# Cross-attention loop: query split done in four pieces between probability tiles on GpSimd, ScalarE copy moved ahead of the exponential, and an extra semaphore step before output stores

A Trainium2 kernel in raw Bass, reviewed for correctness before it was run.

## The reference

~~~python
import numpy as np
import jax
import jax.numpy as jnp
def _softmax(x, axis=-1):
    return jax.nn.softmax(x, axis=axis)
def _gelu(x):
    return jax.nn.gelu(x, approximate=True)
def _silu(x):
    return jax.nn.silu(x)
def _sigmoid(x):
    return jax.nn.sigmoid(x)
def _layernorm(x, axis=-1, eps=1e-05):
    m = jnp.mean(x, axis=axis, keepdims=True)
    v = jnp.var(x, axis=axis, keepdims=True)
    return (x - m) / jnp.sqrt(v + eps)
def _scatter_add(tgt, idx, src, axis=0):
    return tgt.at[idx].add(src)
def _segment_sum(src, seg, n):
    return jax.ops.segment_sum(src, seg, n)
kernel_name = 'mk_xattn_ffn_d1_seqx_r4_b41011'
def setup_inputs(seed: int=0):
    np.random.seed(seed)
    _w = jnp.asarray
    def _rec_inputs():
        import jax
        import jax.numpy as jnp
        _rk = jax.random.key(seed)
        x = -0.0005207 + 1.001 * jax.random.normal(jax.random.fold_in(_rk, 1), (16, 100, 1024), jnp.float32)
        _lenS = 100 - jax.random.randint(jax.random.fold_in(_rk, 7), (16,), 0, max(1, 100 // 4) + 1, jnp.int32)
        _lenS2 = 361 - jax.random.randint(jax.random.fold_in(_rk, 8), (16,), 0, max(1, 361 // 4) + 1, jnp.int32)
        _ctx_4096P = jax.random.normal(jax.random.fold_in(_rk, 11), (16, 16, 1024), jnp.float32)
        _ctx_4096c = jax.random.dirichlet(jax.random.fold_in(_rk, 511), 0.3 * jnp.ones((16,), jnp.float32), (16, 361))
        _ctx_4096t = jnp.einsum('bsk,bkd->bsd', _ctx_4096c, _ctx_4096P)
        _ctx_4096t = _ctx_4096t * jax.lax.rsqrt(jnp.mean(jnp.square(_ctx_4096t)) + 1e-12) * 0.953939
        ctx_4096 = -0.00010331 + 0.999899 * (_ctx_4096t + 0.3 * jax.random.normal(jax.random.fold_in(_rk, 611), (16, 361, 1024), jnp.float32))
        return (x, ctx_4096)
    x, ctx_4096 = _rec_inputs()
    def _L0_xattn_setup():
        import jax, jax.numpy as jnp
        import numpy as np
        import math
        HIDDEN = 1024
        N_HEADS = 32
        HEAD_DIM = 128
        N_KV_HEADS = 4
        N_GROUPS = N_HEADS // N_KV_HEADS
        key = jax.random.key(seed)
        ks = jax.random.split(key, 6)
        B, NL, S = (8, 64, 1024)
        latents = jax.random.normal(ks[0], (B, NL, HIDDEN), dtype=jnp.float32)
        context = jax.random.normal(ks[1], (B, S, HIDDEN), dtype=jnp.float32)
        scale = 1.0 / math.sqrt(HIDDEN)
        Wq = jax.random.normal(ks[2], (HIDDEN, N_HEADS * HEAD_DIM), dtype=jnp.float32) * scale
        Wk = jax.random.normal(ks[3], (HIDDEN, N_KV_HEADS * HEAD_DIM), dtype=jnp.float32) * scale
        Wv = jax.random.normal(ks[4], (HIDDEN, N_KV_HEADS * HEAD_DIM), dtype=jnp.float32) * scale
        Wo = jax.random.normal(ks[5], (N_HEADS * HEAD_DIM, HIDDEN), dtype=jnp.float32) * scale
        return {'latents': latents, 'context': context, 'Wq': Wq, 'Wk': Wk, 'Wv': Wv, 'Wo': Wo}
    _L0_xattn_all = _L0_xattn_setup()
    _L0_xattn_in = {k: v for k, v in _L0_xattn_all.items() if k in ('Wq', 'Wk', 'Wv', 'Wo')}
    del _L0_xattn_all
    def _L0_ffn_setup():
        import jax, jax.numpy as jnp
        import numpy as np
        DIM = 1024
        INTER = 3584
        SPARSITY = 64
        RANK = 16
        key = jax.random.key(seed)
        ks = jax.random.split(key, 5)
        B, T = (64, 1)
        x = jax.random.normal(ks[0], (B, T, DIM), dtype=jnp.float32)
        c1_w = jax.random.normal(ks[1], (RANK, DIM), dtype=jnp.float32) * (1.0 / np.sqrt(DIM))
        c2_w = jax.random.normal(ks[2], (INTER, RANK), dtype=jnp.float32) * (1.0 / np.sqrt(RANK))
        w1 = jax.random.normal(ks[3], (INTER, DIM), dtype=jnp.float32) * (1.0 / np.sqrt(DIM))
        w2t = jax.random.normal(ks[4], (INTER, DIM), dtype=jnp.float32) * (1.0 / np.sqrt(INTER))
        return {'x': x, 'c1_w': c1_w, 'c2_w': c2_w, 'w1': w1, 'w2t': w2t}
    _L0_ffn_all = _L0_ffn_setup()
    _L0_ffn_in = {k: v for k, v in _L0_ffn_all.items() if k in ('c1_w', 'c2_w', 'w1', 'w2t')}
    del _L0_ffn_all
    return {'x': x, 'ctx_4096': ctx_4096, 'L0_xattn_Wq': _L0_xattn_in['Wq'], 'L0_xattn_Wk': _L0_xattn_in['Wk'], 'L0_xattn_Wv': _L0_xattn_in['Wv'], 'L0_xattn_Wo': _L0_xattn_in['Wo'], 'L0_ffn_c1_w': _L0_ffn_in['c1_w'], 'L0_ffn_c2_w': _L0_ffn_in['c2_w'], 'L0_ffn_w1': _L0_ffn_in['w1'], 'L0_ffn_w2t': _L0_ffn_in['w2t']}
def reference(x, ctx_4096, L0_xattn_Wq, L0_xattn_Wk, L0_xattn_Wv, L0_xattn_Wo, L0_ffn_c1_w, L0_ffn_c2_w, L0_ffn_w1, L0_ffn_w2t):
    import jax
    import jax.numpy as jnp
    def _L0_xattn_ref(latents, context, Wq, Wk, Wv, Wo):
        import jax, jax.numpy as jnp
        import numpy as np
        import math
        HIDDEN = 1024
        N_HEADS = 32
        HEAD_DIM = 128
        N_KV_HEADS = 4
        N_GROUPS = N_HEADS // N_KV_HEADS
        b, q_len, _ = latents.shape
        kv_len = q_len + context.shape[1]
        hidden_states = jnp.concatenate([context, latents], axis=1)
        q = (latents @ Wq).reshape(b, q_len, N_KV_HEADS, N_GROUPS, HEAD_DIM)
        k = (hidden_states @ Wk).reshape(b, kv_len, N_KV_HEADS, HEAD_DIM)
        v = (hidden_states @ Wv).reshape(b, kv_len, N_KV_HEADS, HEAD_DIM)
        scale = 1.0 / math.sqrt(HEAD_DIM)
        scores = jnp.einsum('bqhgd,bkhd->bhgqk', q, k) * scale
        attn = jax.nn.softmax(scores.astype(jnp.float32), axis=-1).astype(q.dtype)
        out = jnp.einsum('bhgqk,bkhd->bqhgd', attn, v)
        out = out.reshape(b, q_len, N_HEADS * HEAD_DIM)
        return out @ Wo
    def _L0_ffn_ref(x, c1_w, c2_w, w1, w2t):
        import jax, jax.numpy as jnp
        import numpy as np
        DIM = 1024
        INTER = 3584
        SPARSITY = 64
        RANK = 16
        B, T, M = x.shape
        xf = x.reshape(B * T, M)
        inter = xf @ c1_w.T @ c2_w.T
        n_blocks = INTER // SPARSITY
        blk = inter.reshape(B * T, n_blocks, SPARSITY)
        idx = jnp.argmax(blk, axis=-1) + jnp.arange(0, INTER, SPARSITY)
        w1_g = w1[idx]
        w2_g = w2t[idx]
        h = jax.nn.relu(jnp.einsum('bkm,bm->bk', w1_g, xf))
        out = jnp.einsum('bk,bkm->bm', h, w2_g)
        return out.reshape(B, T, M)
    x = x + _L0_xattn_ref(_layernorm(x, axis=-1), ctx_4096, L0_xattn_Wq, L0_xattn_Wk, L0_xattn_Wv, L0_xattn_Wo)
    x = x + _L0_ffn_ref(_layernorm(x, axis=-1), L0_ffn_c1_w, L0_ffn_c2_w, L0_ffn_w1, L0_ffn_w2t)
    return x
_drawn_inputs = setup_inputs
def setup_inputs(seed=0):
    import zlib
    import numpy as np
    out = dict(_drawn_inputs(seed))
    spreads = {}
    factors = {}
    for name, (base, spread) in spreads.items():
        noise = np.random.default_rng([zlib.crc32(name.encode()), seed]).standard_normal(out[name].shape)
        drawn = base * np.exp(spread * noise) if base else spread * noise
        out[name] = jnp.asarray(drawn.astype(out[name].dtype))
    for name, factor in factors.items():
        out[name] = (out[name] * factor).astype(out[name].dtype)
    return out
~~~

## The kernel before

This version passed the check below.

Parts that the change does not touch are left out, as marked.

~~~python
from contextlib import ExitStack
import concourse.bass as bass
from concourse import mybir
ALU = mybir.AluOpType
ACT = mybir.ActivationFunctionType
AX = mybir.AxisListType
F32 = mybir.dt.float32
F32R = mybir.dt.float32r
BF16 = mybir.dt.bfloat16
P = 128
EPS = 1e-5
PAIRS = ((0, 0), (0, 1), (1, 0))
def product(pe, out, left, right, chunks):
    for c in range(chunks):
        for a, b in PAIRS:
            last = pe.matmul(out, left(a, c), right(b, c),
                             start=(c == 0 and (a, b) == PAIRS[0]),
                             stop=(c == chunks - 1 and (a, b) == PAIRS[-1]))
    return last
def make_identity(nc, ident, ident_bf, made):
    with nc.Block() as block:
        @block.gpsimd
# ... lines 23 to 29 left out
def split_kv_weights(nc, sem, sources, wkv):
# ... lines 31 to 33 left out
    with ExitStack() as mem:
        raw = mem.enter_context(nc.sbuf_tensor("kvw_raw", [P, 2, chunks, width], F32))
# ... lines 36 to 41 left out
        def _(act):
            for w in range(2):
                act.wait_ge(landed[w], 16)
                act.activation(wkv[:, w, 0], raw[:, w], ACT.Copy).then_inc(high, 1)
        @block.vector
        def _(dve):
            for w in range(2):
                dve.wait_ge(high, w + 1)
                dve.tensor_tensor(wkv[:, w, 1], raw[:, w], wkv[:, w, 0].bitcast(F32),
                                  ALU.subtract).then_inc(low, 1)
def normalise(nc, sem, name, source, xt, ident):
    batches, rows, hidden = source.shape
# ... lines 54 to 58 left out
    high, low = sem(name + "_high"), sem(name + "_low")
    waited = sem(name + "_waited")
    STEPS = 7
    with ExitStack() as mem:
        def sb(n, shape, dt=F32):
            return mem.enter_context(nc.sbuf_tensor(f"{name}_{n}", shape, dt))
# ... lines 65 to 69 left out
        turned_ps = [mem.enter_context(nc.psum_tensor(f"{name}_ps{i}", [P, chunks, P], F32)) for i in range(2)]
        block = mem.enter_context(nc.Block())
        @block.sync
        def _(sp):
            for b in range(2):
                sp.dma_start(raw[b][:rows, :], source[b]).then_inc(landed[b], 16)
            with sp.Fori(0, batches // 2 - 1) as i:
                for b in range(2):
                    sp.wait_ge(used, 2 * i + b + 1)
                    sp.dma_start(raw[b][:rows, :],
                                 source[bass.ds(2 * i + b + 2, 1)].rearrange("a r n -> (a r) n")).then_inc(landed[b], 16)
        @block.vector
        def _(dve):
            def norm(k, p):
# ... lines 84 to 89 left out
                dve.wait_ge(step, STEPS * b + 1)
                dve.sem_inc(waited, 1)
                dve.bn_aggr(m[:rows, :], s[:rows, :, :]).then_inc(step, 1)
                dve.wait_ge(step, STEPS * b + 2)
# ... lines 94 to 97 left out
                dve.scalar_tensor_tensor(out=v[:rows, 3:4], in0=v[:rows, 2:3], scalar=v[:rows, 2:3],
                                         in1=v[:rows, 0:1], op0=ALU.mult, op1=ALU.mult).then_inc(step, 1)
                dve.wait_ge(step, STEPS * b + 5)
                dve.tensor_scalar(v[:rows, 4:5], v[:rows, 3:4], -0.5, 1.5, ALU.mult, ALU.add).then_inc(step, 1)
                dve.wait_ge(step, STEPS * b + 6)
                dve.tensor_tensor(v[:rows, 5:6], v[:rows, 2:3], v[:rows, 4:5], ALU.mult).then_inc(step, 1)
                dve.wait_ge(step, STEPS * b + 7)
                dve.tensor_scalar(xn[p][:rows, :], raw[p][:rows, :], m[:rows, 0:1], v[:rows, 5:6],
                                  ALU.subtract, ALU.mult).then_inc(ready, 1)
            def low_part(b, p):
                dve.wait_ge(high, b + 1)
                at = slice(b * rows, b * rows + rows) if isinstance(b, int) else bass.ds(b * rows, rows)
                dve.tensor_tensor(xt[:, 1, :, at], turned_ps[p][:, :, :rows], xt[:, 0, :, at].bitcast(F32),
                                  ALU.subtract).then_inc(low, 1)
            norm(0, 0)
            with dve.Fori(0, batches // 2 - 1) as i:
# ... lines 114 to 126 left out
        def _(act):
# ... lines 128 to 130 left out
            def high_part(b, p):
                act.wait_ge(turned, b + 1)
                at = slice(b * rows, b * rows + rows) if isinstance(b, int) else bass.ds(b * rows, rows)
                act.activation(xt[:, 0, :, at], turned_ps[p][:, :, :rows], ACT.Copy).then_inc(high, 1)
            root(0, 0)
            with act.Fori(0, batches // 2 - 1) as i:
# ... lines 137 to 157 left out
def project_queries(nc, sem, wq, xt, q_dram, xt_dram, scale, batches, rows):
# ... lines 159 to 168 left out
    with ExitStack() as mem:
        def sb(n, shape, dt=F32):
            return mem.enter_context(nc.sbuf_tensor(n, shape, dt))
# ... lines 172 to 174 left out
        acc = mem.enter_context(nc.psum_tensor("q_acc", [P, 2, tiles, 512], F32))
# ... lines 176 to 179 left out
        def _(sp):
            def load(h, p):
                at = slice(h * P, (h + 1) * P) if isinstance(h, int) else bass.ds(h * P, P)
                sp.dma_start(raw[p][:, :, :], wq_v[:, :, at]).then_inc(landed[p], 16)
            def store(h, p):
                sp.wait_ge(out_act, 2 * h + 2 + 4)
# ... lines 186 to 190 left out
            for part in range(2):
                sp.dma_start(xt_dram[part], xt[:, part].bitcast(F32)).then_inc(saved, 16)
            with sp.Fori(0, heads // 2 - 1) as i:
                for p in range(2):
# ... lines 195 to 209 left out
        def _(act):
            def split(k, p):
                act.wait_ge(landed[p], 16 * (k + 1))
                act.activation(w[p][:, 0], raw[p][:, :, :], ACT.Copy).then_inc(high, 1)
            def evacuate(k, p):
                h = 2 * k + p
# ... lines 216 to 230 left out
        def _(dve):
            def split(k, p):
                dve.wait_ge(high, 2 * k + p + 1)
                dve.tensor_tensor(w[p][:, 1], raw[p][:, :, :], w[p][:, 0].bitcast(F32),
                                  ALU.subtract).then_inc(low, 1)
            def evacuate(k, p):
                h = 2 * k + p
                dve.wait_ge(stage_free[p], 16 * (k + 1))
                for t in (1, 3):
                    dve.wait_ge(summed, tiles * h + t + 1)
                    dve.tensor_scalar(stage[p][:, t * width:(t + 1) * width], acc[:, p, t, :width], scale, None,
                                      ALU.mult).then_inc(out_dve, 1)
            split(0, 0)
            split(0, 1)
# ... lines 245 to 251 left out
        def _(pe):
            with pe.Fori(0, heads // 2) as i:
                for p in range(2):
                    h = 2 * i + p
                    pe.wait_ge(low, h + 1)
                    for t in range(tiles):
                        pe.wait_ge(out_act if t % 2 == 0 else out_dve, 2 * h + t // 2 + 1)
                        product(pe, acc[:, p, t, :width], lambda a, c: w[p][:, a, c, :],
                                lambda a, c: xt[:, a, c, t * width:(t + 1) * width], chunks).then_inc(summed, 1)
def attend(nc, sem, ctx, xt_dram, q_dram, wkv, o_dram, ident):
# ... lines 262 to 270 left out
    NC = len(kv_chunks)
# ... lines 272 to 276 left out
    NT = len(tiles)
    N = groups * NT
    first_o = chunks + groups + NC
    U = first_o + 2 * groups
    SB, TB, JB, RB, LAG = 3, 2, 3, 4, 3
# ... lines 282 to 289 left out
    o_free = [sem(f"o_free{i}") for i in range(2)]
    cleared, waited = sem("attend_cleared"), sem("attend_waited")
    with ExitStack() as mem:
        def sb(n, shape, dt=F32):
            return mem.enter_context(nc.sbuf_tensor(n, shape, dt))
# ... lines 295 to 306 left out
        scores = mem.enter_context(nc.psum_tensor("scores", [P, SB, 512], F32))
        turned = mem.enter_context(nc.psum_tensor("turned", [P, TB, 512], F32))
        shared = mem.enter_context(nc.psum_tensor("shared", [P, JB, 512], F32))
        block = mem.enter_context(nc.Block())
        q_v = q_dram.rearrange("b d (g h) r -> g b d (h r)", g=groups)
        o_v = o_dram.rearrange("(g h) d (b r) -> g b d h r", g=groups, b=batches)
        def shared_bank(u):
            if u < chunks:
                return shared[:, u % JB, :keys_ctx]
            if u < chunks + groups:
                return shared[:, u % JB, :kvp]
            n = kv_chunks[u - chunks - groups][1]
            return shared[:n, u % JB, :]
        def shared_part(u, part, dt):
            if u < chunks:
                return hst[:, part, u, :keys_ctx].bitcast(dt)
            if u < chunks + groups:
                return kt[:, part, u - chunks, :].bitcast(dt)
            k = u - chunks - groups
            return v[:kv_chunks[k][1], part, k, :].bitcast(dt)
        def turned_tile(i, n):
            return turned[:, i % TB, :NC * tile].rearrange("p (k n) -> p k n", k=NC)[:, :, :n]
        @block.sync
        def _(sp):
            def load_ctx(b):
                rows_b = ctx[bass.ds(b, 1)].rearrange("a r n -> (a r) n")
                sp.dma_start(ctx_raw[:, :full, :],
                             rows_b[:full * P, :].rearrange("(c p) n -> p c n", p=P)).then_inc(ctx_landed, 16)
                sp.dma_start(ctx_raw[:keys_ctx - full * P, full, :], rows_b[full * P:, :]).then_inc(ctx_landed, 16)
            def load_q(b, g):
                sp.dma_start(q_raw[g % 2][:, :],
                             q_v[g, bass.ds(b, 1)].rearrange("a d n -> (a d) n")).then_inc(q_landed[g % 2], 16)
            def batch(b, last):
                sp.wait_ge(shared_free, U * b + JB)
                for part in range(2):
                    sp.dma_start(hst[:, part, :, keys_ctx:kv].bitcast(F32),
                                 xt_dram[part, :, :, bass.ds(b * rows, rows)]).then_inc(lat_landed, 16)
                load_q(b, 0)
                load_q(b, 1)
                if not last:
                    sp.wait_ge(shared_full, U * b + chunks)
                    load_ctx(b + 1)
                for g in range(groups):
                    sp.wait_ge(shared_free, U * b + first_o + 2 * g + 2 + JB)
                    sp.dma_start(o_v[g, bass.ds(b, 1)].rearrange("a d h r -> (a d) h r"),
                                 o[g % 2][:, :].rearrange("p (h r) -> p h r", h=per)).then_inc(o_free[g % 2], 16)
                    if g + 2 < groups:
                        sp.wait_ge(q_split, groups * b + g + 1)
                        load_q(b, g + 2)
            load_ctx(0)
            with sp.Fori(0, batches - 1) as b:
                batch(b, False)
            batch(batches - 1, True)
            for p in range(2):
                sp.wait_ge(o_free[p], 16 * (1 + groups // 2 * batches))
        @block.gpsimd
        def _(pool):
            pool.memset(hst[:, :, :, kv:].bitcast(F32), 0.0).then_inc(cleared, 1)
            pool.memset(probs[:, :, :], 0.0).then_inc(cleared, 1)
            pool.sem_inc(shared_free, JB)
            pool.sem_inc(o_free[0], 16)
            pool.sem_inc(o_free[1], 16)
            def split_q(b, g):
                pool.wait_ge(q_landed[g % 2], 16 * (groups // 2 * b + g // 2 + 1))
                if g >= 2:
                    pool.wait_ge(s_full, N * b + NT * (g - 1))
                pool.sem_inc(waited, 1)
                pool.tensor_copy(q[g % 2][:, 0, :], q_raw[g % 2][:, :]).then_inc(q_high, 1)
                pool.wait_ge(q_high, groups * b + g + 1)
                pool.tensor_tensor(q[g % 2][:, 1, :], q_raw[g % 2][:, :], q[g % 2][:, 0, :].bitcast(F32),
                                   ALU.subtract).then_inc(q_split, 1)
            with pool.Fori(0, batches) as b:
                split_q(b, 0)
                split_q(b, 1)
                for i in range(N):
                    g, t = divmod(i, NT)
                    n = tiles[t][1]
                    pool.wait_ge(inverted, N * b + i + 1)
                    pool.sem_inc(waited, 1)
                    pool.tensor_scalar(probs[:n, i % RB, :kv], probs[:n, i % RB, :kv], inverse[:n, i % RB:i % RB + 1],
                                       1.0, ALU.mult, ALU.mult).then_inc(scaled, 1)
                    if t == 2 and 1 <= g and g + 1 < groups:
                        split_q(b, g + 1)
        @block.tensor
        def _(pe):
            pe.wait_ge(cleared, 2)
            with pe.Fori(0, batches) as b:
                def take(u):
                    pe.wait_ge(shared_free, U * b + u + 1)
                    return shared[:, u % JB]
                pe.wait_ge(ctx_landed, 32 * (b + 1))
                for c in range(chunks):
                    bank = take(c)
                    for r, (a, n) in enumerate(row_chunks):
                        last = pe.transpose(bank[:, a:a + n], ctx_raw[:n, r, c * P:(c + 1) * P], ident[:n, :n])
                    last.then_inc(shared_full, 1)
                pe.wait_ge(lat_landed, 32 * (b + 1))
                pe.wait_ge(shared_free, U * b + chunks + JB)
                for g in range(groups):
                    bank = take(chunks + g)
                    product(pe, bank[:, :kvp], lambda a, c: wkv[:, 0, a, c, g * P:(g + 1) * P],
                            lambda a, c: hst[:, a, c, :], chunks).then_inc(shared_full, 1)
                for k, (at, n) in enumerate(kv_chunks):
                    bank = take(chunks + groups + k)
                    product(pe, bank[:n, :], lambda a, c: hst[:, a, c, at:at + n],
                            lambda a, c: wkv[:, 1, a, c, :], chunks).then_inc(shared_full, 1)
                def score(i):
                    g, t = divmod(i, NT)
                    at, n = tiles[t]
                    if t == 0:
                        pe.wait_ge(q_split, groups * b + g + 1)
                    if i >= SB:
                        pe.wait_ge(exped, N * b + i - SB + 1)
                    product(pe, scores[:n, i % SB, :kvp], lambda a, c: q[g % 2][:, a, at:at + n],
                            lambda a, c: kt[:, a, g, :], 1).then_inc(s_full, 1)
                def turn(i):
                    t = i % NT
                    n = tiles[t][1]
                    pe.wait_ge(scaled, N * b + i + 1)
                    if i >= TB:
                        pe.wait_ge(pt_low, N * b + i - TB + 1)
                    for k in range(NC):
                        last = pe.transpose(turned[:, i % TB, k * tile:k * tile + n],
                                            probs[:n, i % RB, k * P:(k + 1) * P], ident[:n, :n])
                    last.then_inc(pt_full, 1)
                def weigh(g, h):
                    pe.wait_ge(pt_low, N * b + NT * g + half_at[h])
                    bank = take(first_o + 2 * g + h)
                    for k, (at, n) in enumerate(kv_chunks):
                        for a, c in PAIRS:
                            last = pe.matmul(bank[:, :half], v[:n, a, k, g * P:(g + 1) * P],
                                             pt[:n, c, k, h * half:(h + 1) * half],
                                             start=(k == 0 and (a, c) == PAIRS[0]),
                                             stop=(k == NC - 1 and (a, c) == PAIRS[-1]))
                    last.then_inc(shared_full, 1)
                pe.wait_ge(shared_free, U * b + first_o + JB)
                for i in range(N + LAG + 2):
                    if i < N:
                        score(i)
                    j = i - LAG
                    if 0 <= j < N:
                        turn(j)
                    for g in range(groups):
                        for h in range(2):
                            if j == NT * g + half_at[h] + 1:
                                weigh(g, h)
        @block.scalar
        def _(act):
            with act.Fori(0, batches) as b:
                for u in range(first_o):
                    act.wait_ge(shared_full, U * b + u + 1)
                    act.activation(shared_part(u, 0, F32R), shared_bank(u), ACT.Copy).then_inc(shared_high, 1)
                for i in range(N + LAG):
                    if i < N:
                        n = tiles[i % NT][1]
                        act.wait_ge(s_max, N * b + i + 1)
                        if i >= RB:
                            act.wait_ge(pt_full, N * b + i - RB + 1)
                        act.activation(probs[:n, i % RB, :kv], scores[:n, i % SB, :kv], ACT.Exp,
                                       bias=negmax[:n, i % RB:i % RB + 1],
                                       accum_out=total[:n, i % RB:i % RB + 1]).then_inc(exped, 1)
                    j = i - LAG
                    if j >= 0:
                        at, n = tiles[j % NT]
                        act.wait_ge(pt_full, N * b + j + 1)
                        act.activation(pt[:, 0, :, at:at + n], turned_tile(j, n), ACT.Copy).then_inc(pt_high, 1)
        @block.vector
        def _(dve):
            with dve.Fori(0, batches) as b:
                for u in range(first_o):
                    dve.wait_ge(shared_high, first_o * b + u + 1)
                    dve.tensor_tensor(shared_part(u, 1, F32R), shared_bank(u), shared_part(u, 0, F32),
                                      ALU.subtract).then_inc(shared_free, 1)
                for i in range(N + LAG + 4):
                    if i < N:
                        n = tiles[i % NT][1]
                        dve.wait_ge(s_full, N * b + i + 1)
                        if i >= RB:
                            dve.wait_ge(exped, N * b + i - RB + 1)
                        dve.tensor_reduce(negmax[:n, i % RB:i % RB + 1], scores[:n, i % SB, :kv], AX.X, ALU.max,
                                          negate=True).then_inc(s_max, 1)
                    if 1 <= i < N + 1:
                        j = i - 1
                        n = tiles[j % NT][1]
                        dve.wait_ge(exped, N * b + j + 1)
                        if j >= RB:
                            dve.wait_ge(scaled, N * b + j - RB + 1)
                        dve.reciprocal(inverse[:n, j % RB:j % RB + 1],
                                       total[:n, j % RB:j % RB + 1]).then_inc(inverted, 1)
                    j = i - LAG
                    if 0 <= j < N:
                        at, n = tiles[j % NT]
                        dve.wait_ge(pt_high, N * b + j + 1)
                        dve.tensor_tensor(pt[:, 1, :, at:at + n], turned_tile(j, n),
                                          pt[:, 0, :, at:at + n].bitcast(F32), ALU.subtract).then_inc(pt_low, 1)
                    for g in range(groups):
                        for h in range(2):
                            if j == NT * g + half_at[h] + 2:
                                dve.wait_ge(shared_full, U * b + first_o + 2 * g + h + 1)
                                dve.wait_ge(o_free[g % 2], 16 * (groups // 2 * b + g // 2 + 1))
                                dve.tensor_copy(o[g % 2][:, h * half:(h + 1) * half],
                                                shared[:, (first_o + 2 * g + h) % JB, :half]).then_inc(shared_free, 1)
def gate_weights(nc, sem, c1, c2, x1t, c1t, c2t, z, ident):
    rank, hidden = c1.shape
# ... lines 511 to 518 left out
    with ExitStack() as mem:
        c1_raw = mem.enter_context(nc.sbuf_tensor("c1_raw", [P, hidden], F32))
        c2_raw = mem.enter_context(nc.sbuf_tensor("c2_raw", [P, blocks, P], F32))
        banks = mem.enter_context(nc.psum_tensor("gate_banks", [P, 8, 512], F32))
# ... lines 523 to 552 left out
        def _(act):
            for h in range(2):
                act.wait_ge(full, h + 1)
                act.activation(c1t[:, 0, 4 * h:4 * h + 4, :], banks[:, h, :].rearrange("p (c n) -> p c n", c=4),
                               ACT.Copy).then_inc(high, 1)
        @block.vector
        def _(dve):
            for h in range(2):
                dve.wait_ge(high, h + 1)
                dve.tensor_tensor(c1t[:, 1, 4 * h:4 * h + 4, :], banks[:, h, :].rearrange("p (c n) -> p c n", c=4),
                                  c1t[:, 0, 4 * h:4 * h + 4, :].bitcast(F32), ALU.subtract).then_inc(done, 1)
            for r in range(rounds):
                dve.wait_ge(full, 3 + r)
# ... lines 566 to 570 left out
def hidden_layer(nc, sem, w1, x1t, c2t, z, h_dram, ident, ident_bf, sparsity):
# ... lines 572 to 585 left out
    stored = [sem(f"h_stored{i}") for i in range(2)]
    waited = sem("gate_waited")
    STEPS = 8
    with ExitStack() as mem:
        def sb(n, shape, dt=F32):
            return mem.enter_context(nc.sbuf_tensor("hid_" + n, shape, dt))
# ... lines 592 to 601 left out
        gate = mem.enter_context(nc.psum_tensor("gate", [P, 2, 512], F32))
        turn = mem.enter_context(nc.psum_tensor("turn", [P, 2, 512], F32))
        acc = mem.enter_context(nc.psum_tensor("hid_acc", [P, tiles, 512], F32))
# ... lines 605 to 643 left out
        def _(pe):
# ... lines 645 to 651 left out
            def gates(j, s):
                lo, n = parts[s]
                pe.sem_inc(waited, 1)
                for k in range(n):
                    last = pe.matmul(gate[:, k // 4, (k % 4) * P:(k % 4 + 1) * P],
# ... lines 657 to 700 left out
        def _(act):
            def high_part(j, p, s):
                act.wait_ge(turned, 2 * j + s + 1)
                act.activation(w[p][:, 0, 4 * s:4 * s + 4, :], turn[:, s, :].rearrange("q (c n) -> q c n", c=4),
                               ACT.Copy).then_inc(high, 1)
            def mask_part(j, s):
                lo, n = parts[s]
                a, e = lo * P, min((lo + n) * P, tokens)
                act.wait_ge(mask_turned, 2 * j + s + 1)
                act.wait_ge(h_out, tiles * (j + 1))
                act.activation(mask_t[:, a:e], turn[:, s, :].bitcast(BF16)[:, :e - a], ACT.Copy).then_inc(mask_out, 1)
            def body(i, p, more):
                j = 2 * i + p
# ... lines 714 to 723 left out
        def _(dve):
            def low_part(j, p, s):
                dve.wait_ge(high, 2 * j + s + 1)
                dve.tensor_tensor(w[p][:, 1, 4 * s:4 * s + 4, :], turn[:, s, :].rearrange("q (c n) -> q c n", c=4),
                                  w[p][:, 0, 4 * s:4 * s + 4, :].bitcast(F32), ALU.subtract).then_inc(low, 1)
            def pick(j, p, s):
                lo, n = parts[s]
# ... lines 731 to 734 left out
                dve.wait_ge(gated, 2 * j + s + 1)
                dve.tensor_reduce(top[:, at], values, AX.X, ALU.max).then_inc(step, 1)
                dve.wait_ge(step, k + 1)
                dve.tensor_tensor(equal[:, at, :], values, spread(top[:, at], g), ALU.is_equal).then_inc(compared, 1)
                dve.wait_ge(compared, 2 * j + s + 1)
                dve.tensor_tensor(equal[:, at, :], equal[:, at, :],
                                  key_bf[:, :].rearrange("q (a c) -> q a c", a=1).to_broadcast([P, g, sparsity]),
                                  ALU.mult).then_inc(step, 1)
                dve.wait_ge(step, k + 2)
                dve.tensor_reduce(lead[:, at], equal[:, at, :], AX.X, ALU.max).then_inc(step, 1)
                dve.wait_ge(step, k + 3)
                dve.tensor_tensor(mask[p][:, at, :], equal[:, at, :], spread(lead[:, at], g),
# ... lines 747 to 751 left out
            def evacuate(i, p, t):
                j = 2 * i + p
                dve.wait_ge(summed, tiles * (j + 1) + t + 1)
                if t == 0:
                    dve.wait_ge(mask_out, 2 * j + 4)
                    dve.wait_ge(stored[p], 16 * (i + 1))
                at = slice(t * width, (t + 1) * width)
                dve.scalar_tensor_tensor(out=h[p][:, at], in0=acc[:, t, :width], scalar=0.0, in1=mask_t[:, at],
                                         op0=ALU.max, op1=ALU.mult).then_inc(h_out, 1)
            def body(i, p, more):
                j = 2 * i + p
# ... lines 763 to 772 left out
            dve.wait_ge(made, 2)
            low_part(0, 0, 0)
            low_part(0, 0, 1)
            pick(0, 0, 0)
            pick(0, 0, 1)
            over_blocks(dve, body)
def project_out(nc, sem, name, left, weights, residual, out):
    chunks, _, tokens = left.shape
    cols = 512
    halves = weights.shape[1] // cols
    per = 4
    quads = chunks // per
    whole = tokens // P
    tail = tokens - whole * P
    tiles = whole + 1
    w_landed = [sem(f"{name}_w_landed{i}") for i in range(2)]
    l_landed = [sem(f"{name}_l_landed{i}") for i in range(2)]
    r_landed = [sem(f"{name}_r_landed{i}") for i in range(2)]
    stored = [sem(f"{name}_stored{i}") for i in range(2)]
    w_high, w_low = sem(name + "_w_high"), sem(name + "_w_low")
    l_high, l_low = sem(name + "_l_high"), sem(name + "_l_low")
    used, added = sem(name + "_used"), sem(name + "_added")
    assert whole % 2 == 0
    with ExitStack() as mem:
        def sb(n, shape, dt=F32):
            return mem.enter_context(nc.sbuf_tensor(f"{name}_{n}", shape, dt))
        w_raw = [sb(f"w_raw{i}", [P, per, cols]) for i in range(2)]
        w = sb("w", [P, 2, chunks, cols], F32R)
        l_raw = [sb(f"l_raw{i}", [P, per, P]) for i in range(2)]
        l = [sb(f"l{i}", [P, 2, per, P], F32R) for i in range(2)]
        res = [sb(f"res{i}", [P, cols]) for i in range(2)]
        y = [sb(f"y{i}", [P, cols]) for i in range(2)]
        acc = [mem.enter_context(nc.psum_tensor(f"{name}_acc{i}", [P, cols], F32)) for i in range(2)]
        block = mem.enter_context(nc.Block())
        left_v = left.rearrange("(q k) d t -> q d k t", k=per)
        w_v = weights.rearrange("(q k p) n -> q p k n", k=per, p=P)
        def over_tiles(eng, h, body):
            base = h * tiles
            body(0, base // 2, base % 2, P)
            with eng.Fori(0, (whole - 2) // 2) as i:
                for s in (1, 2):
                    body(2 * i + s, i + (base + s) // 2, (base + s) % 2, P)
            for last in (whole - 1, whole):
                body(last, (base + last) // 2, (base + last) % 2, P if last < whole else tail)
        @block.sync
        def _(sp):
            def rows_of(tt, h, rows):
                return bass.ds(tt * P, rows), slice(h * cols, (h + 1) * cols)
            def store(tt, h, i, p, rows):
                sp.wait_ge(added, 2 * i + p + 1 + 2)
                sp.dma_start(out[rows_of(tt, h, rows)], y[p][:rows, :]).then_inc(stored[p], 16)
            for h in range(halves):
                def tile_loads(tt, i, p, rows):
                    n = 2 * i + p
                    sp.dma_start(res[p][:rows, :], residual[rows_of(tt, h, rows)]).then_inc(r_landed[p], 16)
                    for m in range(quads):
                        if isinstance(tt, int) and tt == 0:
                            sp.wait_ge(w_low, h * quads + m + 1)
                            sp.dma_start(w_raw[(h * quads + m) % 2][:, :, :],
                                         w_v[m, :, :, h * cols:(h + 1) * cols]).then_inc(w_landed[(h * quads + m) % 2], 16)
                        sp.wait_ge(l_low, n * quads + m + 1)
                        sp.dma_start(l_raw[(p * quads + m) % 2][:, :, :rows],
                                     left_v[m][:, :, bass.ds(tt * P, rows)]).then_inc(l_landed[(p * quads + m) % 2], 16)
                        if m == 3 and not (isinstance(i, int) and n == 0):
                            if isinstance(tt, int) and tt == 0:
                                store(whole, h - 1, i + p - 1, 1 - p, tail)
                            else:
                                store(tt - 1, h, i + p - 1, 1 - p, P)
                over_tiles(sp, h, tile_loads)
            store(whole, halves - 1, (halves * tiles - 1) // 2, (halves * tiles - 1) % 2, tail)
            for p in range(2):
                sp.wait_ge(stored[p], 16 * (1 + halves * tiles // 2))
        @block.gpsimd
        def _(pool):
            pool.sem_inc(w_low, 2)
            pool.sem_inc(l_low, 2)
            pool.sem_inc(used, 2)
            pool.sem_inc(added, 2)
            pool.sem_inc(stored[0], 16)
            pool.sem_inc(stored[1], 16)
        @block.scalar
        def _(act):
            for h in range(halves):
                def high_parts(tt, i, p, rows):
                    n = 2 * i + p
                    for m in range(quads):
                        j = p * quads + m
                        if isinstance(tt, int) and tt == 0:
                            g = h * quads + m
                            act.wait_ge(w_landed[g % 2], 16 * (g // 2 + 1))
                            if h:
                                act.wait_ge(used, 2 + ((tiles - 1) * quads + m + 1) + (h - 1) * tiles * quads)
                            act.activation(w[:, 0, m * per:(m + 1) * per], w_raw[g % 2][:, :, :],
                                           ACT.Copy).then_inc(w_high, 1)
                        act.wait_ge(l_landed[j % 2], 16 * (i * quads + j // 2 + 1))
                        act.wait_ge(used, n * quads + m + 1)
                        act.activation(l[j % 2][:, 0, :, :rows], l_raw[j % 2][:, :, :rows],
                                       ACT.Copy).then_inc(l_high, 1)
                over_tiles(act, h, high_parts)
        @block.vector
        def _(dve):
            def add(i, p, rows):
                dve.wait_ge(used, 2 + quads * (2 * i + p + 1))
                dve.wait_ge(r_landed[p], 16 * (i + 1))
                dve.wait_ge(stored[p], 16 * (i + 1))
                dve.tensor_tensor(y[p][:rows, :], acc[p][:rows, :], res[p][:rows, :], ALU.add).then_inc(added, 1)
            for h in range(halves):
                def low_parts(tt, i, p, rows):
                    n = 2 * i + p
                    for m in range(quads):
                        j = p * quads + m
                        if isinstance(tt, int) and tt == 0:
                            g = h * quads + m
                            dve.wait_ge(w_high, g + 1)
                            dve.tensor_tensor(w[:, 1, m * per:(m + 1) * per], w_raw[g % 2][:, :, :],
                                              w[:, 0, m * per:(m + 1) * per].bitcast(F32),
                                              ALU.subtract).then_inc(w_low, 1)
                        dve.wait_ge(l_high, n * quads + m + 1)
                        dve.tensor_tensor(l[j % 2][:, 1, :, :rows], l_raw[j % 2][:, :, :rows],
                                          l[j % 2][:, 0, :, :rows].bitcast(F32), ALU.subtract).then_inc(l_low, 1)
                        if m == 1 and not (isinstance(n, int) and n == 0):
                            before = tail if isinstance(tt, int) and tt == 0 else P
# ... lines 895 to 898 left out
        def _(pe):
            for h in range(halves):
                def sums(tt, i, p, rows):
                    n = 2 * i + p
                    pe.wait_ge(added, n + 1)
                    for m in range(quads):
                        j = p * quads + m
# ... lines 906 to 908 left out
                        for k in range(per):
                            for a, c in PAIRS:
                                last = pe.matmul(acc[p][:rows, :], l[j % 2][:, a, k, :rows], w[:, c, m * per + k, :],
                                                 start=(m == 0 and k == 0 and (a, c) == PAIRS[0]),
                                                 stop=(m == quads - 1 and k == per - 1 and (a, c) == PAIRS[-1]))
                        last.then_inc(used, 1)
                over_tiles(pe, h, sums)
def cross_attention_and_sparse_ffn(nc, x, ctx, wq, wk, wv, wo, c1, c2, w1, w2t, out):
# ... lines 917 to 926 left out
    def scratch(name, shape, dt=F32):
        return nc.dram_tensor(name, shape, dt).ap()
    with ExitStack() as ctx_all:
        def sem(name):
            return ctx_all.enter_context(nc.semaphore(name))
        def sb(mem, name, shape, dt=F32):
            return mem.enter_context(nc.sbuf_tensor(name, shape, dt))
# ... lines 934 to 962 left out
_INS = ['x', 'ctx_4096', 'L0_xattn_Wq', 'L0_xattn_Wk', 'L0_xattn_Wv', 'L0_xattn_Wo',
        'L0_ffn_c1_w', 'L0_ffn_c2_w', 'L0_ffn_w1', 'L0_ffn_w2t']
def kernel(**inputs):
# ... lines 966 to 971 left out
    for name in _INS:
        a = _np.ascontiguousarray(inputs[name])
        arrays[f"in_{name}_dram"] = a
        args.append(nc.dram_tensor(f"in_{name}_dram", a.shape, _mybir.dt.from_np(a.dtype), kind="ExternalInput").ap())
    shape = inputs['x'].shape
    args.append(nc.dram_tensor("out_0_dram", shape, _mybir.dt.from_np(_np.dtype('float32')), kind="ExternalOutput").ap())
# ... lines 978 to 981 left out
~~~

## The change

The query split for the next KV group used to run on GpSimd as one long pair of instructions that held up the scaling of probability tiles. It is now cut into high and low parts of two halves, each placed after a different tile's scaling, with `q_high` and `q_split` counting two per group. ScalarE now copies the turned tile `i - LAG` before it takes the exponential of tile `i`, so that the value product gets its operand earlier. The output projection's store puts a `sem_inc` between its wait and its DMA.

~~~diff
--- before.py
+++ after.py
@@ -350,9 +350,9 @@
                     sp.wait_ge(shared_free, U * b + first_o + 2 * g + 2 + JB)
                     sp.dma_start(o_v[g, bass.ds(b, 1)].rearrange("a d h r -> (a d) h r"),
                                  o[g % 2][:, :].rearrange("p (h r) -> p h r", h=per)).then_inc(o_free[g % 2], 16)
                     if g + 2 < groups:
-                        sp.wait_ge(q_split, groups * b + g + 1)
+                        sp.wait_ge(q_split, 2 * (groups * b + g + 1))
                         load_q(b, g + 2)
             load_ctx(0)
             with sp.Fori(0, batches - 1) as b:
                 batch(b, False)
@@ -365,29 +365,36 @@
             pool.memset(probs[:, :, :], 0.0).then_inc(cleared, 1)
             pool.sem_inc(shared_free, JB)
             pool.sem_inc(o_free[0], 16)
             pool.sem_inc(o_free[1], 16)
-            def split_q(b, g):
-                pool.wait_ge(q_landed[g % 2], 16 * (groups // 2 * b + g // 2 + 1))
-                if g >= 2:
-                    pool.wait_ge(s_full, N * b + NT * (g - 1))
-                pool.sem_inc(waited, 1)
-                pool.tensor_copy(q[g % 2][:, 0, :], q_raw[g % 2][:, :]).then_inc(q_high, 1)
-                pool.wait_ge(q_high, groups * b + g + 1)
-                pool.tensor_tensor(q[g % 2][:, 1, :], q_raw[g % 2][:, :], q[g % 2][:, 0, :].bitcast(F32),
-                                   ALU.subtract).then_inc(q_split, 1)
+            def split_q(b, g, part, h):
+                at = slice(h * half, (h + 1) * half)
+                if part == 0 and h == 0:
+                    pool.wait_ge(q_landed[g % 2], 16 * (groups // 2 * b + g // 2 + 1))
+                    if g >= 2:
+                        pool.wait_ge(s_full, N * b + NT * (g - 1))
+                    pool.sem_inc(waited, 1)
+                if part == 0:
+                    pool.tensor_scalar(q[g % 2][:, 0, at], q_raw[g % 2][:, at], 1.0, 1.0,
+                                       ALU.mult, ALU.mult).then_inc(q_high, 1)
+                else:
+                    pool.wait_ge(q_high, 2 * (groups * b + g) + h + 1)
+                    pool.tensor_tensor(q[g % 2][:, 1, at], q_raw[g % 2][:, at], q[g % 2][:, 0, at].bitcast(F32),
+                                       ALU.subtract).then_inc(q_split, 1)
             with pool.Fori(0, batches) as b:
-                split_q(b, 0)
-                split_q(b, 1)
+                for g in range(2):
+                    for h in range(2):
+                        for part in range(2):
+                            split_q(b, g, part, h)
                 for i in range(N):
                     g, t = divmod(i, NT)
                     n = tiles[t][1]
                     pool.wait_ge(inverted, N * b + i + 1)
                     pool.sem_inc(waited, 1)
                     pool.tensor_scalar(probs[:n, i % RB, :kv], probs[:n, i % RB, :kv], inverse[:n, i % RB:i % RB + 1],
                                        1.0, ALU.mult, ALU.mult).then_inc(scaled, 1)
-                    if t == 2 and 1 <= g and g + 1 < groups:
-                        split_q(b, g + 1)
+                    if 1 <= g and g + 1 < groups and 0 <= t - 1 < 4:
+                        split_q(b, g + 1, (t - 1) % 2, (t - 1) // 2)
         @block.tensor
         def _(pe):
             pe.wait_ge(cleared, 2)
             with pe.Fori(0, batches) as b:
@@ -413,9 +420,9 @@
                 def score(i):
                     g, t = divmod(i, NT)
                     at, n = tiles[t]
                     if t == 0:
-                        pe.wait_ge(q_split, groups * b + g + 1)
+                        pe.wait_ge(q_split, 2 * (groups * b + g + 1))
                     if i >= SB:
                         pe.wait_ge(exped, N * b + i - SB + 1)
                     product(pe, scores[:n, i % SB, :kvp], lambda a, c: q[g % 2][:, a, at:at + n],
                             lambda a, c: kt[:, a, g, :], 1).then_inc(s_full, 1)
@@ -456,21 +463,21 @@
                 for u in range(first_o):
                     act.wait_ge(shared_full, U * b + u + 1)
                     act.activation(shared_part(u, 0, F32R), shared_bank(u), ACT.Copy).then_inc(shared_high, 1)
                 for i in range(N + LAG):
+                    j = i - LAG
+                    if j >= 0:
+                        at, n = tiles[j % NT]
+                        act.wait_ge(pt_full, N * b + j + 1)
+                        act.activation(pt[:, 0, :, at:at + n], turned_tile(j, n), ACT.Copy).then_inc(pt_high, 1)
                     if i < N:
                         n = tiles[i % NT][1]
                         act.wait_ge(s_max, N * b + i + 1)
                         if i >= RB:
                             act.wait_ge(pt_full, N * b + i - RB + 1)
                         act.activation(probs[:n, i % RB, :kv], scores[:n, i % SB, :kv], ACT.Exp,
                                        bias=negmax[:n, i % RB:i % RB + 1],
                                        accum_out=total[:n, i % RB:i % RB + 1]).then_inc(exped, 1)
-                    j = i - LAG
-                    if j >= 0:
-                        at, n = tiles[j % NT]
-                        act.wait_ge(pt_full, N * b + j + 1)
-                        act.activation(pt[:, 0, :, at:at + n], turned_tile(j, n), ACT.Copy).then_inc(pt_high, 1)
         @block.vector
         def _(dve):
             with dve.Fori(0, batches) as b:
                 for u in range(first_o):
@@ -790,9 +797,9 @@
     r_landed = [sem(f"{name}_r_landed{i}") for i in range(2)]
     stored = [sem(f"{name}_stored{i}") for i in range(2)]
     w_high, w_low = sem(name + "_w_high"), sem(name + "_w_low")
     l_high, l_low = sem(name + "_l_high"), sem(name + "_l_low")
-    used, added = sem(name + "_used"), sem(name + "_added")
+    used, added, waited = sem(name + "_used"), sem(name + "_added"), sem(name + "_waited")
     assert whole % 2 == 0
     with ExitStack() as mem:
         def sb(n, shape, dt=F32):
             return mem.enter_context(nc.sbuf_tensor(f"{name}_{n}", shape, dt))
@@ -819,8 +826,9 @@
             def rows_of(tt, h, rows):
                 return bass.ds(tt * P, rows), slice(h * cols, (h + 1) * cols)
             def store(tt, h, i, p, rows):
                 sp.wait_ge(added, 2 * i + p + 1 + 2)
+                sp.sem_inc(waited, 1)
                 sp.dma_start(out[rows_of(tt, h, rows)], y[p][:rows, :]).then_inc(stored[p], 16)
             for h in range(halves):
                 def tile_loads(tt, i, p, rows):
                     n = 2 * i + p
~~~

## The check

The check is the build for the chip, then a run in the instruction-level simulator with its race detector on. The run must end, and the outputs must be finite and agree with the reference within bounds. The ways it can end:

A. it passes
B. a data race: two accesses to the same memory (SBUF, PSUM or DRAM) that nothing orders, a PSUM bank conflict among them
C. a semaphore race: a wait that different increments can meet, or an increment or clear that is not ordered with a wait and can change what the wait sees
D. deadlock or hang: instructions wait on each other for ever, whether the build finds the cycle, the simulator stops, or the run times out
E. NaN or inf turns up in an output or on the way
F. wrong values: finite, but they differ from the reference by more than the check allows
G. a read of memory that was never written or still holds another tile's data, or an access out of bounds
H. the build refuses the kernel: no space, an operand or instruction that the hardware rules do not allow, or a check of the builder such as low-precision accumulation
I. the chip stops the program with an error

## The review, before the run

The hidden lines leave some constants to be inferred. There are 8 hidden chunks, 4 groups and 461 keys, so `NC` is 4, `first_o` is 16 and `U` is 24. Each group has 800 query columns, so `half` is 400 and `NT` is probably 7. The second half of `weigh` reads the last tile, and its only guard is `pe.wait_ge(pt_low, N * b + NT * g + half_at[h])`. `half_at[1]` must therefore equal `NT`.

**Counts of `q_high` and `q_split`.** Each group adds two to each. The low part waits for `2 * (groups * b + g) + h + 1`, and pieces run as high 0, low 0, high 1, low 1 in both places. SP and PE wait for `2 * (groups * b + g + 1)`. These agree on every trip.

**Reuse of `q` and `q_raw`.** For `g >= 2` the first piece waits for `s_full` at `N * b + NT * (g - 1)`, so all score products of group g-2 have read `q`. Later pieces follow it in Pool order. The reload of `q_raw` waits for both halves. Safe.

**ScalarE order.** Copy(i-3) needs turn(i-3), which follows score(i) on PE. Score(i) needs exp(i-3), already issued. The exponential needs only `s_max` and `pt_full` of i-4. `pt`, `probs` and `turned` keep their guards, since each wait moved with its instruction. No cycle and no race arise here.

**`project_out`.** `waited` is only incremented, and nothing waits on it. The wait on `added` still precedes the DMA in SP order. Safe.

**Operands.** Multiplying by 1.0 twice on GpSimd, SBUF to SBUF, keeps the value. The instruction form is already used for `probs`. No PSUM operand is involved.

**Where Pool blocks for the next query load.** This deserves the least trust. The first piece was issued at `t == 2`. It is now issued at `t - 1 == 0`, which is t = 1, and it carries the wait on `q_landed`.

Take batch 0, pool index i = NT + 1 = 8, so g = 1 and t = 1. Pool scales tile 8, then calls `split_q(b, 2, 0, 0)` and waits for `q_landed[0]` to reach 32. Only `load_q(b, 0)` has landed there, so it stands at 16.

The missing load is `load_q(b, 2)` on SP. It sits behind `sp.wait_ge(shared_free, U * b + first_o + 2 * g + 2 + JB)` with g = 0, a value of 16 + 2 + 3 = 21. That needs both output halves of group 0 evacuated.

DVE evacuates half 1 at `j == NT * g + half_at[h] + 2`, which is j = 9. In that same DVE trip the low subtraction of tile 9 comes first, behind `dve.wait_ge(pt_high, N * b + j + 1)`. That needs ScalarE's copy of tile 9, which waits for `pt_full`. PE's turn(9) waits for `scaled >= 10`.

Pool has scaled tiles 0 to 8, so `scaled` is 9. Tile 9 is scaled only after the blocked `split_q`. `scaled` has no initial credit: the `sem_inc` lines cover only `shared_free` and `o_free`. `shared_free` rests at 3 + 16 + 1 = 20, one short of 21.

The ring is Pool (`q_landed`), SP (`shared_free`), DVE (`pt_high`), ScalarE (`pt_full`), PE (`scaled`) and back to Pool. The numbers change with `NT`, but the shape does not: evacuation always follows the low part of tile t = 2 in the next group, and Pool now blocks after t = 1. The old `t == 2` was the earliest place that works. The ScalarE reorder does not break the ring, since tile 9 is never scaled.

Nothing earlier in batch 0 looks like a race or a build refusal.

A 4%, B 2%, C 1%, D 90%, E 0.5%, F 1%, G 0.5%, H 1%, I 0%.

Forecast: D

## The result

The version deadlocked.

~~~text
DeadlockException: Deadlock detected!
simulate(): machine quiescent with 7 timeline(s) still parked — deadlock:
  core 0 I-1096: parked on SemWait { wait: SyncWait { sync_type: semaphore, id: 127, ant_name: Some("q_landed0"), wait_mode: sem_ge_reg, wait_value: None, wait_reg: Some("Pool_tmp_1092") }, receive_overhead_ns: 8 }
  core 0 I-1677: parked on SemWait { wait: SyncWait { sync_type: semaphore, id: 138, ant_name: Some("scaled"), wait_mode: sem_ge_reg, wait_value: None, wait_reg: Some("PE_tmp_1670") }, receive_overhead_ns: 12 }
  core 0 I-2142: parked on SemWait { wait: SyncWait { sync_type: semaphore, id: 139, ant_name: Some("pt_full"), wait_mode: sem_ge_reg, wait_value: None, wait_reg: Some("Activation_tmp_2122") }, receive_overhead_ns: 8 }
  core 0 I-2144: parked on DeviceAcquire { device: Engine { engine: Activation, component: WAIT_STAGE }, role: OTHER, parts: DeviceParts { mask: 65535, mode: 0 } }
  core 0 I-2461: parked on SemWait { wait: SyncWait { sync_type: semaphore, id: 140, ant_name: Some("pt_high"), wait_mode: sem_ge_reg, wait_value: None, wait_reg: Some("DVE_tmp_2409") }, receive_overhead_ns: 7 }
  core 0 I-2463: parked on DeviceAcquire { device: Engine { engine: DVE, component: WAIT_STAGE }, role: OTHER, parts: DeviceParts { mask: 65535, mode: 0 } }
  core 0 I-929: parked on SemWait { wait: SyncWait { sync_type: semaphore, id: 131, ant_name: Some("shared_free"), wait_mode: sem_ge_reg, wait_value: None, wait_reg: Some("SP_tmp_926") }, receive_overhead_ns: 0 }
  Core 0: DVE waits for ACT, ACT waits for PE, PE waits for PL, PL waits for SP, SP waits for DVE.
  The program has branches, so an instruction said to be still to come may never run.
  Core 0: DVE is stuck at I-2461 (TensorTensor, kernel.py:507): pt_high (Sem140) is 9 and must be >= 10. ACT I-2080 (Activation, kernel.py:471) adds 1 on each pass of its loop, and ACT is stuck in that loop at I-2142; 27 more instructions would add to it.
  Core 0: ACT is stuck at I-2142 (Activation, kernel.py:471): pt_full (Sem139) is 9 and must be >= 10. PE I-1537 (Matmult, kernel.py:436) adds 1 on each pass of its loop, and PE is stuck in that loop at I-1677; 27 more instructions would add to it.
  Core 0: PE is stuck at I-1677 (EventSemaphore, just before kernel.py:436): scaled (Sem138) is 9 and must be >= 10. PL I-1049 (TensorScalarPtr, kernel.py:393) adds 1 on each pass of its loop, and PL is stuck in that loop at I-1096; 27 more instructions would add to it.
[cut]
~~~

## The repair

A later version passed the same check. Against the failing version:

~~~diff
--- before.py
+++ after.py
@@ -340,25 +340,25 @@
                 sp.wait_ge(shared_free, U * b + JB)
                 for part in range(2):
                     sp.dma_start(hst[:, part, :, keys_ctx:kv].bitcast(F32),
                                  xt_dram[part, :, :, bass.ds(b * rows, rows)]).then_inc(lat_landed, 16)
                 load_q(b, 0)
                 load_q(b, 1)
                 if not last:
                     sp.wait_ge(shared_full, U * b + chunks)
                     load_ctx(b + 1)
+                for g in range(2, groups):
+                    sp.wait_ge(q_split, 2 * (groups * b + g - 1))
+                    load_q(b, g)
                 for g in range(groups):
                     sp.wait_ge(shared_free, U * b + first_o + 2 * g + 2 + JB)
                     sp.dma_start(o_v[g, bass.ds(b, 1)].rearrange("a d h r -> (a d) h r"),
                                  o[g % 2][:, :].rearrange("p (h r) -> p h r", h=per)).then_inc(o_free[g % 2], 16)
-                    if g + 2 < groups:
-                        sp.wait_ge(q_split, 2 * (groups * b + g + 1))
-                        load_q(b, g + 2)
             load_ctx(0)
             with sp.Fori(0, batches - 1) as b:
                 batch(b, False)
             batch(batches - 1, True)
             for p in range(2):
                 sp.wait_ge(o_free[p], 16 * (1 + groups // 2 * batches))
         @block.gpsimd
         def _(pool):
             pool.memset(hst[:, :, :, kv:].bitcast(F32), 0.0).then_inc(cleared, 1)
@@ -833,18 +833,19 @@
                 def tile_loads(tt, i, p, rows):
                     n = 2 * i + p
                     sp.dma_start(res[p][:rows, :], residual[rows_of(tt, h, rows)]).then_inc(r_landed[p], 16)
                     for m in range(quads):
                         if isinstance(tt, int) and tt == 0:
                             sp.wait_ge(w_low, h * quads + m + 1)
                             sp.dma_start(w_raw[(h * quads + m) % 2][:, :, :],
                                          w_v[m, :, :, h * cols:(h + 1) * cols]).then_inc(w_landed[(h * quads + m) % 2], 16)
                         sp.wait_ge(l_low, n * quads + m + 1)
+                        sp.sem_inc(waited, 1)
                         sp.dma_start(l_raw[(p * quads + m) % 2][:, :, :rows],
                                      left_v[m][:, :, bass.ds(tt * P, rows)]).then_inc(l_landed[(p * quads + m) % 2], 16)
                         if m == 3 and not (isinstance(i, int) and n == 0):
                             if isinstance(tt, int) and tt == 0:
                                 store(whole, h - 1, i + p - 1, 1 - p, tail)
                             else:
                                 store(tt - 1, h, i + p - 1, 1 - p, P)
                 over_tiles(sp, h, tile_loads)
             store(whole, halves - 1, (halves * tiles - 1) // 2, (halves * tiles - 1) % 2, tail)
~~~

## Which parts matter

Each of these was run through the same check:

- only the part of the repair at lines 349 to 349 (from `for g in range(groups):`) of the failing version: failed with a data race ("RaceCondition: Single-core race (core 0) / WRITE(q_raw0) without proper synchronization with prior op READ(q_raw0) which is Pool instruction #31, but this WRITE is only synchronized with Pool instructions through #30. The current op is SDMA packets on HWDGE queue of SP (qSPDynamicHW) engines 0,1,2,3,4,5,6,7,8,9,10,11,12,13,14,15 (#95 on engine 0). / Prior Instruction I-1118 :  PL TensorTensor wait:S[q_high]>=R[Pool_tmp_1115] out=[dt.float32r@q_parts0_set+800:[[1600, 128], [1, 400]]] in=[dt.float32@q_raw0_set:[[800, 128], [1, 400]], dt.float32@q_parts0_se")
- only the part of the repair at lines 353 to 355 (from `if g + 2 < groups:`) of the failing version: deadlocked, as before
- only the part of the repair at lines 842 to 842 (from `sp.dma_start(l_raw[(p * quads + m) % 2][:, :, :rows],`) of the failing version: deadlocked, as before
- the repair without its part at lines 349 to 349 (from `for g in range(groups):`) of the failing version: deadlocked, as before
- the repair without its part at lines 353 to 355 (from `if g + 2 < groups:`) of the failing version: failed with a data race ("RaceCondition: Single-core race (core 0) / WRITE(q_raw0) without proper synchronization with prior op READ(q_raw0) which is Pool instruction #31, but this WRITE is only synchronized with Pool instructions through #30. The current op is SDMA packets on HWDGE queue of SP (qSPDynamicHW) engines 0,1,2,3,4,5,6,7,8,9,10,11,12,13,14,15 (#95 on engine 0). / Prior Instruction I-1118 :  PL TensorTensor wait:S[q_high]>=R[Pool_tmp_1115] out=[dt.float32r@q_parts0_set+800:[[1600, 128], [1, 400]]] in=[dt.float32@q_raw0_set:[[800, 128], [1, 400]], dt.float32@q_parts0_se")
- the repair without its part at lines 842 to 842 (from `sp.dma_start(l_raw[(p * quads + m) % 2][:, :, :rows],`) of the failing version: passed the check

## Why

**The fault.** Two program orders conflict. On SP, `load_q(b, g + 2)` stands after the store's wait `sp.wait_ge(shared_free, U * b + first_o + 2 * g + 2 + JB)`. On Pool, the change starts the next group's split under `0 <= t - 1 < 4`, that is at t = 1. The old condition was `t == 2`. The first piece carries `pool.wait_ge(q_landed[g % 2], ...)`, and scaling of later tiles stands behind it.

**Sizes.** The tool names one ScalarE copy and "27 more instructions", so N = 28 fits, and with 4 groups NT = 7. `half` = 400 agrees with the 800-wide `q_raw0` in the race message. `first_o = chunks + groups + NC` is 16 with the three counts inferred from shapes, and `half_at[1]` = 7 is inferred from `weigh`'s guard, as the lines that set them are left out.

**Each engine in code order, batch 0:**
- Pool has scaled tiles 0 to 8, so `scaled` is 9. After tile 8 (g = 1, t = 1) it waits for group 2 in `q_raw[0]`. Scaling of tile 9 comes after that wait.
- SP waits at the g = 0 store for `shared_free` >= 21. `load_q(b, 2)` comes after it.
- DVE, at j = 9, waits for `pt_high` >= 10. The evacuation of group 0's second half comes later in that trip, so `shared_free` stays at 3 + 16 + 1 = 20.
- ScalarE's copy of tile 9 waits for `pt_full` >= 10.
- PE's turn(9) waits for `scaled` >= 10, which Pool would supply next.

The tool prints `pt_high`, `pt_full` and `scaled` at 9 against 10, and the same ring of five engines. `weigh(0, 1)` precedes turn(9) on PE (j = 8), so the sums were issued. What blocks them is the low part of tile 9, placed before their evacuation on DVE.

In the old order Pool scaled tile 9 first and waited afterwards, so the evacuation could proceed.

**The repair.** The new loop over `range(2, groups)` issues groups 2 and 3 before any store of that batch. Its wait, `q_split` >= `2 * (groups * b + g - 1)`, asks only that the group that last used the same `q_raw` buffer has been split. Groups 0 and 1 are split before Pool's tile loop, so no output evacuation of that batch is involved. The loads no longer stand behind SP's wait on DVE's evacuation, and the ring is broken.

Deleting the old `if g + 2 < groups:` load is the other half. With both loads present, the second rewrites `q_raw0` under a Pool read, and the detector reports that race. With the deletion alone the run deadlocks. By the code, groups 2 and 3 are then never loaded.

The `sp.sem_inc(waited, 1)` before the `l_raw` load is unrelated. The repair without it passed, and alone it still deadlocked.

**Not settled.** SP's numbers are not in the part of the message shown. The ScalarE reorder and the store's `sem_inc` were not tested apart. Both remain in the passing version, and the ring above does not use the position of the exponential. Starting the pieces at t = 2 (`0 <= t - 2 < 4`) should also avoid this ring, as in the version before. Not run.

## On a chip

The same program would be expected to hang on a chip and end in a timeout, because the ring is made of semaphore waits in each engine's own instruction order and depends on no timing. The Trainium skill, "Debugging Trainium Hangs", names an unsatisfiable set of semaphore waits as a cause of hangs; no chip run is shown.

## The review in hindsight

The review was right, and the tool confirms its ring and its count for `scaled`, 9 against 10. The deciding step was to set Pool's new waiting point (after tile 8) beside SP's order, and then to ask what DVE must pass before it evacuates: "In that same DVE trip the low subtraction of tile 9 comes first".

Checking that `scaled` has no initial credit closed the last way out. Moving only the ScalarE copy earlier was rightly judged unable to break the ring.

One sentence is too broad: "The old `t == 2` was the earliest place that works." That holds only while SP keeps its loads behind the stores. The repair keeps the first piece at t = 1 and passes, because it moves the loads. The review treated SP's order as fixed there.

"The numbers change with `NT`, but the shape does not" also rests on `half_at[1]` equal to `NT`, which the review had inferred from `weigh`'s guard.

## What to carry to other kernels

When a wait is moved earlier in an engine's stream, list the work that now stands behind it, and check whether the awaited event depends on any of that work through the other engines. Include the engine that issues the DMAs: a prefetch written after a store's wait in that engine's stream cannot be issued before that wait is met, even if its own buffer has long been free. When a load is moved, remove the old one in the same edit; here either half of that edit without the other failed, by a race or by a deadlock.
